# A change to a kernel

A Trainium2 kernel in raw Bass. Each change is traced through the code before it is run; then its result is given, and at the end why.

## The inputs

From the reference program:

~~~python
kernel_name = 'mk_flamingo_gated_d4_seqx_r8_b2e90d'
~~~

The reference program's inputs, by name, type and shape:

~~~text
x: float32 [8, 128, 128]
ctx_1024: float32 [8, 77, 128]
g_xattn: float32 [4]
g_ffn: float32 [4]
L0_xattn_W: float32 [128, 128]
L0_xattn_b: float32 [128]
L0_ffn_clip_x: float32 [1]
L0_ffn_clip_down: float32 [1]
L0_ffn_w_gate: float32 [352, 128]
L0_ffn_w_up: float32 [352, 128]
L0_ffn_w_down: float32 [128, 352]
L1_xattn_Wq: float32 [128, 128]
L1_xattn_bq: float32 [128]
L1_xattn_Wk: float32 [128, 128]
L1_xattn_bk: float32 [128]
L1_xattn_Wv: float32 [128, 128]
L1_xattn_bv: float32 [128]
L1_xattn_Wo: float32 [128, 128]
L1_xattn_bo: float32 [128]
L1_ffn_w_gate: float32 [512, 128]
L1_ffn_w_up: float32 [512, 128]
L1_ffn_w_down: float32 [128, 512]
L2_xattn_w_sim: float32 [384]
L2_xattn_b_sim: float32 [1]
L2_xattn_W_qv: float32 [512, 128]
L2_xattn_b_qv: float32 [128]
L2_ffn_w_gate: float32 [352, 128]
L2_ffn_w_up: float32 [352, 128]
L2_ffn_w_down: float32 [128, 352]
L3_xattn_w_q: float32 [128, 128]
L3_xattn_w_k: float32 [128, 128]
L3_xattn_w_v: float32 [128, 128]
L3_xattn_w_o: float32 [128, 128]
L3_ffn_W_in: float32 [128, 512]
L3_ffn_b_in: float32 [512]
L3_ffn_W_out: float32 [512, 128]
L3_ffn_b_out: float32 [128]
~~~

## The kernel

This version passes the check below. Parts that the changes do not touch are left out, as marked.

~~~python
from contextlib import ExitStack
import concourse.bass as bass
from concourse import mybir
F32 = mybir.dt.float32
BF16 = mybir.dt.bfloat16
ALU = mybir.AluOpType
ACT = mybir.ActivationFunctionType
AX = mybir.AxisListType
P = 128
B = 8
HB = B // 2
HT = HB * P
S = 77
# ... lines 14 to 16 left out
ROUND = 12582912.0
# ... lines 18 to 60 left out
def flamingo_stack(nc, x, ctx_in, g_xattn, g_ffn,
# ... lines 62 to 65 left out
    with ExitStack() as ctx:
# ... lines 67 to 84 left out
        ident = sb("ident", [P, P])
# ... lines 86 to 99 left out
        HQ = sb("HQ", [P, 4096])
# ... lines 101 to 116 left out
        PT = HQ[0:S + 1, 2816:2816 + B * P].rearrange("p (b t) -> p b t", b=B)
# ... lines 118 to 165 left out
        PTT = HQ[:, 0:2 * NCH * P].rearrange("p (u c t) -> p u c t", u=2, c=NCH)
# ... lines 167 to 171 left out
        WF1r = HQ
# ... lines 173 to 216 left out
        F4N = HQ[:, 0:2 * W4]
        F4A = HQ[:, 2 * W4:4 * W4]
# ... lines 219 to 238 left out
        SBK = [SB4[:, i, :] for i in range(4)]
        TB = [bank(f"TB{i}") for i in range(2)]
# ... lines 241 to 259 left out
        s_act_step = signal("act_step")
# ... lines 261 to 474 left out
        def _(eng):
            v = nc.gpsimd
            steps = [0]
            def step(ins):
                steps[0] += 1
                ins.then_inc(s_pool_step, 1)
            def settle():
                eng.wait_ge(s_pool_step, steps[0])
            step(v.memset(ident[:, :], 0.0))
# ... lines 484 to 490 left out
            step(v.affine_select(out=ident[:, :], in_=ident[:, :], compare_op=ALU.not_equal, fill=1.0,
                            base=0, pattern=[[-1, P]], channel_multiplier=1))
            settle()
            v.tensor_copy(identb[:, :], ident[:, :]).then_inc(s_consts, 1)
            v.tensor_scalar(centre[:, :], ident[:, :], -1.0 / P, None, ALU.add).then_inc(s_centre, 1)
# ... lines 496 to 561 left out
            for op in (ALU.add, ALU.subtract):
                for t in (win, wout):
                    step(v.tensor_tensor(t, t, rnd[:, :].to_broadcast([P, 4 * P]), op))
                settle()
            v.tensor_tensor(WOUTd[:, :, :], WOUT[:, :, :],
                            wouts[:, :].unsqueeze(2).to_broadcast([P, 4, P]), ALU.mult).then_inc(s_win_code, 1)
            rsqrt_and_guard(3, 0, 1e-5 / 127.0, s_f1_tiny)
            rsqrt_and_guard(3, 1, 1e-5 / 127.0, s_f1_tiny)
            eng.wait_ge(s_wf1_code, 1)
            v.memset(H2P[0][:, :, I0:384], 0.0).then_inc(s_pads, 1)
            block_keys(H3, KT3, KB3, hmask3, s_kb3, 4)
            rsqrt(4, 0)
            rsqrt(4, 1)
            eng.wait_ge(s_ld_qv, 32)
            add_bias(bqv, 2, z_count(4, 1))
            rsqrt_and_guard(5, 0, 1e-12, s_f4_tiny)
            def fp4_times_scale(n, dst, nb):
                k = (n % 2) * NB4
                eng.wait_ge(s_f4_r, n + 1)
                r = F4N[:, k * 16:(k + nb) * 16].rearrange("p (k s) -> p k s", s=16)
                m = f4s[:, k:k + nb]
                if len(dst.shape) == 4:
                    r = r.rearrange("p (b k) s -> p b k s", b=dst.shape[1])
                    m = m.rearrange("p (b k) -> p b k", b=dst.shape[1]).unsqueeze(3).to_broadcast(list(dst.shape))
                else:
                    m = m.unsqueeze(2).to_broadcast([P, nb, 16])
                v.tensor_tensor(dst, r, m, ALU.mult).then_inc(s_f4_done, 1)
            rsqrt_and_guard(5, 1, 1e-12, s_f4_tiny)
            fp4_times_scale(1, ZQ[:, HB:B, :].rearrange("p b (k s) -> p (b k) s", s=16), HB * P // 16)
            for q in range(3):
                if q == 2:
                    eng.wait_ge(s_h_ready, 22)
                    v.memset(H2P[1][:, :, I0:384], 0.0).then_inc(s_pads, 1)
                b = 2 * q % HB
                fp4_times_scale(2 + q, H2P[q // 2][:, b:b + 2, 0:I0].rearrange("p b (k s) -> p b k s", s=16), NB4)
            for l in range(6, 8):
                rsqrt(l, 0)
                rsqrt(l, 1)
            eng.wait_ge(s_x_ready, XR[7])
            eng.wait_ge(s_z_ready, z_count(7, 1))
            eng.wait_ge(s_tbo, 1)
            v.tensor_tensor(XB[:, :, :], X[:, :, :],
                            tbo[:, :].unsqueeze(1).to_broadcast([P, B, P]), ALU.add).then_inc(s_xb, 1)
        @block.scalar
        def _(eng):
            act = nc.scalar.activation
            def evac(dst, src, name):
                act(dst, src, ACT.Copy).then_inc(name, 1)
            eng.wait_ge(s_consts, 1)
            flat = VC1[:, :, :, :].rearrange("p b c k -> p (b c k)")
            evac(flat, zero[:, 0:1].to_broadcast(list(flat.shape)), s_v_zero)
            def half(t, g):
                return t[:, g * HB:(g + 1) * HB, :]
            def cols(bank_, n=P, count=HB):
                return bank_[:, 0:count * n].rearrange("p (b d) -> p b d", d=n)
            def z_transposed(l, g):
                eng.wait_ge(s_zt_psum, ZTN[l] + g + 1)
                evac(half(ZT, g), cols(TB[g]), s_zt)
            def context(g):
                eng.wait_ge(s_ct_psum, g + 1)
                evac(half(CT, g), TB[g][:, 0:HB * S].rearrange("p (b s) -> p b s", s=S), s_ct)
            def tokens(g):
                eng.wait_ge(s_zt_psum, g + 1)
                evac(half(ZT, g), cols(OB[g]), s_zt)
            def keyed(g):
                eng.wait_ge(s_ld_b0, 32)
                eng.wait_ge(s_tq_psum, g + 1)
                act(half(TQT, g), SBK[1 + g][:, 0:HB * S].rearrange("p (b s) -> p b s", s=S),
                    ACT.Identity, bias=b0col[:, 0:1]).then_inc(s_tqt, 1)
            def exponentials(g):
                eng.wait_ge(s_s_sub, g + 1)
                eng.wait_ge(s_rstd, g + 1)
                for b in range(g * HB, (g + 1) * HB):
                    act(PR[:, b, :], PR[:, b, :], ACT.Exp, scale=rstd[:, b:b + 1]).then_inc(s_a0_exp, 1)
            def first_values(g):
                eng.wait_ge(s_u0_psum, g + 1)
                evac(U0[0:S, g * HB:(g + 1) * HB, :], OB[g][0:S, :].rearrange("p (b d) -> p b d", d=P), s_u0)
            def probabilities(g):
                eng.wait_ge(s_pt_psum, g + 1)
                evac(half(PT, g), SBK[2 + g][0:S + 1, :].rearrange("p (b d) -> p b d", d=P), s_pt)
# ... lines 642 to 649 stand in the diff
            context(1)
            keyed(1)
            exponentials(0)
            tokens(1)
            first_values(0)
            first_values(1)
            eng.wait_ge(s_ld_small, 64)
            act(tg[:, :], gates[:, :], ACT.Tanh).then_inc(s_gates_act, 1)
            act(clip_e[:, :], clips[:, :], ACT.Exp, scale=-1.0).then_inc(s_gates_act, 1)
            probabilities(0)
            exponentials(1)
            rectified(0)
            eng.wait_ge(s_w3t_psum, 1)
            evac(W3T[:, :, :], cols(TB[0]), s_w3t)
            probabilities(1)
            def absolute_sums(k):
                eng.wait_ge(s_ld_f1, 48)
                act(WF1r[:, 512 * k:512 * (k + 1)], WF1[:, 4 * k:4 * k + 4, :].rearrange("p c d -> p (c d)"),
                    ACT.Abs, accum_out=wsum[:, k:k + 1]).then_inc(s_wf1_sum, 1)
            absolute_sums(0)
            rectified(1)
            nc.scalar.preload_act_table(ACT.Silu)
            absolute_sums(1)
            absolute_sums(2)
            for g, src in enumerate((TB[1], SBK[3])):
                eng.wait_ge(s_ct2_psum, g + 1)
                act(CR[:, g * HB:(g + 1) * HB, :],
                    src[0:1, 0:HB * S].rearrange("p (b s) -> p b s", s=S),
                    ACT.Identity, bias=bsim[0:1, 0:1]).then_inc(s_cr, 1)
            def copies(jobs, wait_name, first, name):
                for n, (dst, src) in enumerate(jobs):
                    eng.wait_ge(wait_name, first + n)
                    evac(dst, src, name)
            def z_transposed_for_codes(k, banks=TB):
                for g in range(2):
                    eng.wait_ge(s_zc_psum, k + g + 1)
                    evac(half(ZT, g), cols(banks[g]), s_zt_codes)
            for g in range(2):
                eng.wait_ge(s_kt_psum, g + 1)
                act(half(KT1, g), SBK[g][:, 0:HB * S].rearrange("p (b s) -> p b s", s=S),
                    ACT.Identity, bias=bk1[:, 0:1]).then_inc(s_kt, 1)
            eng.wait_ge(s_wf0_psum, 1)
            evac(WF0T[:, :, :], TBb[0][:, 0:6 * P].rearrange("p (c d) -> p c d", d=P), s_wf0t)
            z_transposed_for_codes(0, OB)
            eng.wait_ge(s_wf1_scale, 1)
            for k in range(2):
                act(WF1r[:, 512 * k:512 * (k + 1)], WF1[:, 4 * k:4 * k + 4, :].rearrange("p c d -> p (c d)"),
                    ACT.Copy, scale=wscale[:, k:k + 1], bias=ROUND).then_inc(s_wf1_sum, 1)
            eng.wait_ge(s_v_ones, 2)
            for g in range(2):
                eng.wait_ge(s_v_psum, g + 1)
                evac(V1[:, g * HB:(g + 1) * HB, :, 0:H1.e].rearrange("p b h e -> p (b h) e"),
                     OB[g][0:S, :].rearrange("p (k e) -> p k e", e=H1.e), s_v)
            act(bq1s[:, :], bq1[:, :], ACT.Copy, scale=float(H1.e) ** -0.5).then_inc(s_act_step, 1)
            for n in range(6):
                g, c = divmod(n, 3)
                r = I0C[c]
                if n == 0:
                    eng.wait_ge(s_f0_gs, 1)
                eng.wait_ge(s_gu, n + 1)
                act(SG[0:r, n * HT:(n + 1) * HT], SBK[2 * (n % 2)][0:r, :],
                    ACT.Silu, scale=gs0[0:r, c:c + 1]).then_inc(s_silu, 1)
                if n == 1:
                    eng.wait_ge(s_wf0_psum, 2)
                    evac(WD0T[:, 0:2, :], TBb[1][:, 0:2 * P].rearrange("p (c d) -> p c d", d=P), s_wf0t)
                    evac(WD0T[0:96, 2, :], TBb[1][0:96, 2 * P:3 * P], s_wf0t)
                if n == 2:
                    eng.wait_ge(s_wf0_psum, 3)
                    evac(wd0row[:, :], TB[1][:, 256:256 + P], s_wf0t)
                if n == 3:
                    act(WF1r[:, 1024:1536], WF1[:, 8:12, :].rearrange("p c d -> p (c d)"),
                        ACT.Copy, scale=wscale[:, 2:3], bias=ROUND).then_inc(s_wf1_sum, 1)
            eng.wait_ge(s_v_psum, 3)
            evac(V3[:, 0:HB, :, 0:H3.e].rearrange("p b h e -> p (b h) e"),
                 OB[1][0:S, :].rearrange("p (k e) -> p k e", e=H3.e), s_v)
            eng.wait_ge(s_wf1_round, 1)
            act(WF1c[:, :, :].rearrange("p c d -> p (c d)"), WF1r[:, 0:1536], ACT.Copy,
                bias=-ROUND).then_inc(s_wf1_code, 1)
            for n in range(6):
                r = I0C[n % 3]
# ... lines 730 to 733 left out
                act(HC[0:r, n * HT:(n + 1) * HT], HQ[0:r, n * HT:(n + 1) * HT],
                    ACT.Copy, bias=-ROUND).then_inc(s_h_code, 1)
# ... lines 736 to 746 left out
            def less_mean(l, g, batches=None):
                for b in batches or range(g * HB, (g + 1) * HB):
                    eng.wait_ge(s_ln_aggr, 2 * HB * l + b + 1)
                    act(Z[:, b, :], X[:, b, :], ACT.Identity, scale=-1.0,
                        bias=meanvar[:, b, 0:1]).then_inc(s_z_ready, 1)
            def attention(l, hd, qscale, qbias, obias, units_before, early=None, between=None, behind=None):
# ... lines 753 to 755 left out
                def queries(g):
                    eng.wait_ge(s_qt_psum, 2 * (l // 4) + g + 1)
                    src = cols((TB[0] if l == 2 else SBK[1], OB[1])[g])
                    if qbias is not None:
                        eng.wait_ge(s_act_step, 1)
                        act(half(QT, g), src, ACT.Identity, bias=qbias, scale=qscale).then_inc(s_qt, 1)
                    else:
                        act(half(QT, g), src, ACT.Copy, scale=qscale).then_inc(s_qt, 1)
# ... lines 764 to 769 left out
                for k in range(hd.units + 2):
                    n = units_before + k
                    if k < hd.units:
                        if l == 6:
                            eng.wait_ge(s_rstd, 2 * l + k // HB + 1)
                        for i in range(2):
                            eng.wait_ge(s_a_sub, 2 * n + i + 1)
                            part = SP[:, k % 2, hd.piece_at(i):hd.piece_at(i) + PIECE]
                            if l == 6:
                                act(part, part, ACT.Exp, scale=rstd[:, k:k + 1]).then_inc(s_a_exp, 1)
# ... lines 780 to 805 left out
                    if l == 2 and k == 0:
                        eng.wait_ge(s_wf2_n, 1)
                        act(W2A, W2N, ACT.Abs, scale=4194304.0).then_inc(s_wf2_abs, 1)
# ... lines 809 to 816 left out
            def silu1(b):
                eng.wait_ge(s_f1_gs, b // HB + 1)
                eng.wait_ge(s_gu, 6 + b + 1)
                act(SG[:, b * 512:(b + 1) * 512], SBK[2 * (b % 2)][:, :], ACT.Silu,
                    scale=gs1[:, b:b + 1]).then_inc(s_silu, 1)
            def scale1(n):
                eng.wait_ge(s_f1_cs, n + 1)
                for b in ((0, 1), (2, 3), (4, 5), (6,), (7,))[n]:
                    act(HQ[:, b * 512:(b + 1) * 512], H[:, b * 512:(b + 1) * 512], ACT.Copy,
                        scale=cs1[:, b:b + 1], bias=ROUND).then_inc(s_f1_q, 1)
            def codes1(b):
                eng.wait_ge(s_h1t_psum, b + 1)
                act(HC[:, b * 512:(b + 1) * 512], TB[b % 2][:, :], ACT.Copy,
# ... lines 830 to 870 left out
            def f4_abs(n, nb):
                at = slice(n % 2 * W4, n % 2 * W4 + nb * 16)
                eng.wait_ge(s_f4_n, n + 1)
                act(F4A[:, at], F4N[:, at], ACT.Abs, scale=4194304.0).then_inc(s_f4_abs, 1)
# ... lines 875 to 915 left out
            for n in range(8):
                g, c = divmod(n, 4)
                eng.wait_ge(s_gu, 22 + n + 1)
                act(H[:, n * HT:(n + 1) * HT], SBK[n % 4][:, :], ACT.Gelu,
                    scale=gs3[:, c:c + 1], bias=bin3[:, c:c + 1]).then_inc(s_gelu, 1)
            eng.wait_ge(s_f3_qi, 1)
            for n in range(4, 8):
                act(SG[:, n * HT:(n + 1) * HT], H[:, n * HT:(n + 1) * HT],
                    ACT.Copy, scale=qi[:, 3:4], bias=ROUND).then_inc(s_f3_q, 1)
        @block.vector
        def _(eng):
            v = nc.vector
            ts, tt, stt = v.tensor_scalar, v.tensor_tensor, v.scalar_tensor_tensor
            steps = [0]
            def step(ins):
                steps[0] += 1
                ins.then_inc(s_dve_step, 1)
                return steps[0]
            def settle():
                eng.wait_ge(s_dve_step, steps[0])
            def half(t, g):
                return t[:, g * HB:(g + 1) * HB, :]
            def hb(g):
                return slice(g * HB, (g + 1) * HB)
            def cols(bank_, n=P, count=HB):
                return bank_[:, 0:count * n].rearrange("p (b d) -> p b d", d=n)
            def absmax(dst, src, axis=AX.X):
                return v.tensor_reduce(dst, src, axis, ALU.max, apply_absolute_value=True)
            def mean_and_variance(g):
                settle()
                for b in range(g * HB, (g + 1) * HB):
                    v.bn_aggr(meanvar[:, b, :], stats[:, b, :]).then_inc(s_ln_aggr, 1)
            def stats_of(l, g, updates=None):
                if l == 0:
                    eng.wait_ge(s_ld_x[g], 16)
                else:
                    eng.wait_ge(s_x_ready, updates)
                for b in range(g * HB, (g + 1) * HB):
                    step(v.bn_stats(stats[:, b, :], X[:, b, :]))
                mean_and_variance(g)
            def normalise(l, g):
                eng.wait_ge(s_rstd, 2 * l + g + 1)
                for b in range(g * HB, (g + 1) * HB):
                    ts(Z[:, b, :], X[:, b, :], meanvar[:, b, 0:1], rstd[:, b:b + 1],
                       ALU.subtract, ALU.mult).then_inc(s_z_ready, 1)
            def layernorm(l, stats=True):
                for g in range(2):
                    if stats:
                        stats_of(l, g, XR[l])
                for g in range(2):
                    normalise(l, g)
            def global_max(k, src, axis):
                absmax(pm[:, 0:1], src, axis).then_inc(s_g_pm, 1)
                global_max_everywhere(k)
            def global_max_everywhere(k):
                eng.wait_ge(s_g_rows, k + 1)
                step(v.tensor_reduce(gm[:, k:k + 1], (SBK[1] if k == 0 else OB[0])[:, 0:P], AX.X, ALU.max))
                settle()
            WF2m = WF2[:, 0:48, :].rearrange("p (c k) s -> p c (k s)", c=6)
            for c in (2, 5):
                step(v.memset(WF0[96:P, c, :], 1.0))
                step(v.memset(WF2m[96:P, c, :], 1.0))
            step(v.memset(hm[:, :], 0.0))
            eng.wait_ge(s_consts, 1)
            for hd, mask in ((H1, hmask1), (H3, hmask3)):
                v.tensor_reduce(
           mask[:, :], ident[:, :].rearrange("p (q h e) -> p h q e", q=4, e=hd.e), AX.XY, ALU.add).then_inc(s_hmasks, 1)
            def softmax_in(g, n):
                eng.wait_ge(s_scores, n)
                step(v.tensor_reduce(mx[:, hb(g)], cols(SBK[g], S), AX.X, ALU.max))
                settle()
                tt(half(PR, g), cols(SBK[g], S),
                   mx[:, hb(g)].unsqueeze(2).to_broadcast([P, HB, S]), ALU.subtract).then_inc(s_s_sub, 1)
            def softmax_sum(g, n):
                if n <= 2:
                    eng.wait_ge(s_a0_exp, HB * n)
                else:
                    eng.wait_ge(s_s_exp, n - 2)
                return step(v.tensor_reduce(sm[:, hb(g)], half(PR, g), AX.X, ALU.add))
            def softmax_inverse(g, done):
                eng.wait_ge(s_dve_step, done)
                return step(v.reciprocal(rc[:, hb(g)], sm[:, hb(g)]))
            def softmax_times(g, done):
                eng.wait_ge(s_dve_step, done)
                tt(half(PN, g)[:, :, 0:S], half(PR, g),
                   rc[:, hb(g)].unsqueeze(2).to_broadcast([P, HB, S]), ALU.mult).then_inc(s_s_norm, 1)
            def softmax_out(g, n):
                softmax_times(g, softmax_inverse(g, softmax_sum(g, n)))
            def rounded_wd0():
                settle()
                step(ts(wd0s[:, :], wd0a[:, :], 1.0 / 127.0, None, ALU.mult))
                settle()
                ts(diag[:, :], ident[:, :], wd0s[:, 0:1], None, ALU.mult).then_inc(s_wf0_code, 1)
                step(v.reciprocal(wd0i[:, :], wd0s[:, :]))
                settle()
                step(ts(WD0q[:, :], WD0[:, :], wd0i[:, 0:1], None, ALU.mult))
                settle()
                ts(WD0c[:, 0:I0], WD0q[:, :], ROUND, ROUND, ALU.add, ALU.subtract).then_inc(s_wf0_code, 1)
            def added0(g):
                eng.wait_ge(s_gates_act, 2)
                eng.wait_ge(s_a0_relu, g + 1)
                stt(half(X, g), half(TMP, g), tg[:, 0:1], half(X, g), ALU.mult, ALU.add).then_inc(s_x_ready, 1)
# ... lines 1018 to 1023 stand in the diff
            eng.wait_ge(s_ld_f0, 80)
            step(absmax(wf0a[:, :], WF0[:, :, :]))
            settle()
            step(ts(wf0s[:, :], wf0a[:, :], 1.0 / 127.0, None, ALU.mult))
            settle()
            inverse_f0 = step(v.reciprocal(wf0i[:, :], wf0s[:, :]))
            softmax_out(1, 2)
            added0(0)
            eng.wait_ge(s_dve_step, inverse_f0)
            scaled_f0 = step(tt(WF0q[:, :, :], WF0[:, :, :], wf0i[:, :].unsqueeze(2).to_broadcast([P, 6, P]), ALU.mult))
            added0(1)
            step(v.tensor_scalar_add(clip_1[:, :], clip_e[:, :], 1.0))
            settle()
            step(v.reciprocal(sig[:, :], clip_1[:, :]))
            normalise(1, 0)
            eng.wait_ge(s_z_ready, z_count(1, 0))
            step(absmax(pm[:, 1:2], half(Z, 0), AX.XY))
            eng.wait_ge(s_dve_step, scaled_f0)
            ts(WF0c[:, :, :], WF0q[:, :, :], ROUND, ROUND, ALU.add, ALU.subtract).then_inc(s_wf0_code, 1)
            normalise(1, 1)
            eng.wait_ge(s_z_ready, z_count(1, 1))
            step(absmax(gm2[:, 0:1], half(Z, 1), AX.XY))
            settle()
            tt(pm[:, 0:1], gm2[:, 0:1], pm[:, 1:2], ALU.max).then_inc(s_g_pm, 1)
            step(absmax(wd0a[:, :], WD0[:, :]))
            eng.wait_ge(s_wf1_mean, 1)
            step(ts(wmean[:, :], SBK[2][:, 0:3], 1.0 / (I1 * P), 1e-5, ALU.mult, ALU.max))
            settle()
            v.reciprocal(wscale[:, :], wmean[:, :]).then_inc(s_wf1_scale, 1)
            global_max_everywhere(0)
            step(ts(qs[:, 0:1], gm[:, 0:1], sig[:, 0:1], 1.0 / 127.0, ALU.mult, ALU.mult))
            settle()
            step(v.reciprocal(qi[:, 0:1], qs[:, 0:1]))
            settle()
            for g in range(2):
                eng.wait_ge(s_zt_codes, g + 1)
                step(ts(half(TMP, g), half(ZT, g), qi[:, 0:1], 127.0, ALU.mult, ALU.min))
                settle()
                step(ts(half(ZQ, g), half(TMP, g), -128.0, ROUND, ALU.max, ALU.add))
                settle()
                ts(half(ZCT, g), half(ZQ, g), ROUND, None, ALU.subtract).then_inc(s_zct0, 1)
                if g == 0:
                    ts(gs0[:, :], wf0s[:, :], qs[:, 0:1], None, ALU.mult).then_inc(s_f0_gs, 1)
            rounded_wd0()
            for n in range(6):
                c = n % 3
                r = I0C[c]
                at = slice(n * HT, (n + 1) * HT)
                eng.wait_ge(s_silu, n + 1)
                eng.wait_ge(s_f0_gs, 1)
                stt(H[0:r, at], SBK[2 * (n % 2) + 1][0:r, :], gs0[0:r, 3 + c:4 + c], SG[0:r, at],
                    ALU.mult, ALU.mult).then_inc(s_h_ready, 1)
                eng.wait_ge(s_h_ready, n + 1)
                step(absmax(hm[0:r, n:n + 1], H[0:r, at]))
            settle()
            absmax(pm[:, 0:1], hm[:, 0:6], AX.X).then_inc(s_g_pm, 1)
            eng.wait_ge(s_wf1_sum, 6)
            ts(WF1r[:, 0:1536], WF1r[:, 0:1536], ROUND + 1.0, ROUND - 1.0, ALU.min, ALU.max).then_inc(s_wf1_round, 1)
            global_max_everywhere(1)
            step(ts(qs[:, 1:2], gm[:, 1:2], sig[:, 1:2], 1.0 / 127.0, ALU.mult, ALU.mult))
            settle()
            step(v.reciprocal(qi[:, 1:2], qs[:, 1:2]))
            step(ts(hscale[:, 0:1], qs[:, 1:2], tg[:, 4:5], None, ALU.mult))
            settle()
            def scaled(n):
                r = I0C[n % 3]
                return step(ts(SG[0:r, n * HT:(n + 1) * HT], H[0:r, n * HT:(n + 1) * HT], qi[:r, 1:2], 127.0,
                               ALU.mult, ALU.min))
            def rounded(n, scaled_done):
                r = I0C[n % 3]
                eng.wait_ge(s_dve_step, scaled_done)
                ts(HQ[0:r, n * HT:(n + 1) * HT], SG[0:r, n * HT:(n + 1) * HT], -128.0, ROUND,
                   ALU.max, ALU.add).then_inc(s_f0_q, 1)
            done = scaled(0)
            for n in range(6):
                after = scaled(n + 1) if n < 5 else None
                if n == 0:
                    eng.wait_ge(s_wf1_code, 1)
                rounded(n, done)
                done = after
            eng.wait_ge(s_wf0t, 4)
            for g in range(2):
# ... lines 1106 to 1109 left out
                tt(half(X, g), half(TMP, g), half(X, g), ALU.add).then_inc(s_x_ready, 1)
# ... lines 1111 to 1113 left out
            def attention(l, hd, units_before, first_half, behind, between):
# ... lines 1115 to 1123 left out
                def divide(u):
# ... lines 1125 to 1132 left out
                    tt(ON[:, 0:hd.ub, :].rearrange("p b (h e) -> p (b h) e", e=hd.e), o[:, :, 0:hd.e],
                       rcu[:, 0:k].unsqueeze(2).to_broadcast([P, k, hd.e]), ALU.mult).then_inc(s_a_on, 1)
                def maxima_and_differences(u):
# ... lines 1136 to 1144 left out
                    def less(i, top_done):
                        eng.wait_ge(s_dve_step, top_done)
                        at = hd.piece_at(i)
                        tt(SP[:, u % 2, at:at + PIECE].rearrange("p (j h s) -> p j h s", j=rows, s=S),
# ... lines 1149 to 1214 left out
            def z_times(g, done):
                eng.wait_ge(s_dve_step, done)
                return step(tt(half(ZQ, g), half(Z, g), qi1[:, hb(g)].unsqueeze(2).to_broadcast([P, HB, P]), ALU.mult))
# ... lines 1218 to 1239 left out
            def inner1(b):
                eng.wait_ge(s_silu, 6 + b + 1)
                tt(H[:, b * 512:(b + 1) * 512], SBK[2 * (b % 2) + 1][:, :],
# ... lines 1243 to 1258 left out
            def out_factors1(g):
                step(tt(co1[:, hb(g)], hr1[:, hb(g)], ut1[:, hb(g)], ALU.mult))
# ... lines 1261 to 1342 left out
            def z_times_hq(g):
                eng.wait_ge(s_hqt, g + 1)
                tt(half(ZHT, g), half(HQT, g), half(ZT, g), ALU.mult).then_inc(s_zht, 1)
# ... lines 1346 to 1383 left out
            def fp4_z_scale(n):
                eng.wait_ge(s_rstd, 10 + n + 1)
                return step(tt(by_token(f4s, n), by_token(f4m, n), per_token(rstd, n), ALU.mult))
# ... lines 1387 to 1390 left out
            def fp4_numbers(n, done):
# ... lines 1392 to 1394 left out
                tt(F4N[:, at.start * 16:at.stop * 16].rearrange("p (k s) -> p k s", s=16), src,
# ... lines 1396 to 1431 left out
            tt(half(ZQ, 0).rearrange("p b (k s) -> p (b k) s", s=16),
# ... lines 1433 to 1443 left out
            scale = fp4_scale(2, top)
            inverse = fp4_inverse(2, scale)
# ... lines 1446 to 1448 left out
            for q in range(1, 4):
                top = fp4_top(2 + q)
                scale = fp4_scale(2 + q, top)
                inverse = fp4_inverse(2 + q, scale)
# ... lines 1453 to 1461 left out
            for i in range(2):
                at = W4 + i * I0
                tt(H2P[1][:, 2 + i, 0:I0].rearrange("p (k s) -> p k s", s=16),
# ... lines 1465 to 1481 left out
            tt(pm[:, 0:1], gm2[:, 0:1], pm[:, 1:2], ALU.max).then_inc(s_g_pm, 1)
# ... lines 1483 to 1503 left out
            def code3(n):
                ts(HQ[:, n * HT:(n + 1) * HT], SG[:, n * HT:(n + 1) * HT], ROUND, None,
# ... lines 1506 to 1525 left out
        def _(eng):
# ... lines 1527 to 1538 left out
            def transpose_z(l, g, n, src=None, name=s_z_ready, sig=s_zt_psum, banks=TB):
                eng.wait_ge(name, n)
                for i, b in halves(g):
                    last = tr(banks[g][:, i * P:(i + 1) * P], (src or Z)[:, b, :], ident[:, :])
                last.then_inc(sig, 1)
            def context(g):
                eng.wait_ge(s_ld_ctx[g], 16)
                for i, b in halves(g):
                    last = tr(TB[g][:, i * S:(i + 1) * S], C[:, b, :], ident[0:S, 0:S])
# ... lines 1548 to 1563 left out
            def transpose_p(g, n, rows=S):
                eng.wait_ge(s_s_norm, n)
                for i, b in halves(g):
                    last = tr(SBK[2 + g][0:rows, i * P:(i + 1) * P], PN[:, b, 0:rows], ident[:, :])
# ... lines 1568 to 1579 left out
            tr(SBK[0][:, 0:P], W0[:, :], ident[:, :])
# ... lines 1581 to 1596 left out
            for k in range(4):
                last = tr(TB[0][:, k * P:(k + 1) * P], W3raw[:, k, :], ident[:, :])
# ... lines 1599 to 1619 left out
            def global_max(k):
                eng.wait_ge(s_g_pm, k + 1)
                mm((SBK[1] if k == 0 else OB[0])[:, 0:P], pm[:, 0:1].to_broadcast([P, P]), ident[:, :],
# ... lines 1623 to 1674 left out
            for c in range(4):
                last = tr(SBK[0][:, c * P:(c + 1) * P], WIN[:, c, :], ident[:, :])
# ... lines 1677 to 1700 left out
            def attention(l, hd, wq, wo, kb, kname, vc, vname, vcount, units_before, x_before, behind=None):
# ... lines 1702 to 1736 left out
                def transpose_probabilities(u):
                    n = units_before + u
                    for t, (k0, k1) in enumerate(GROUPS):
# ... lines 1740 to 1744 left out
                        for k in range(k0, k1):
                            last = tr(TB[(3 * n + t) % 2][:, (k - k0) * P:(k - k0 + 1) * P],
                                      SP[:, u % 2, k * P:(k + 1) * P], ident[:, :])
# ... lines 1748 to 1771 left out
                def transpose_heads(u):
# ... lines 1773 to 1776 left out
                    for i in range(hd.ub):
                        last = tr((OB if u < hd.units - 1 else TB)[1][:, i * P:(i + 1) * P], ON[:, i, :], ident[:, :])
# ... lines 1779 to 1842 left out
            def transpose_h1(b):
# ... lines 1844 to 1848 left out
                for c in range(4):
                    last = tr(TB[b % 2][:, c * P:(c + 1) * P], HQ[:, b * 512 + c * P:b * 512 + (c + 1) * P],
                              ident[:, :])
# ... lines 1852 to 1914 left out
            tr(TB[0][0:B, 0:P], mxc[:, :], ident[:, :]).then_inc(s_bt_row, 1)
# ... lines 1916 to 1919 left out
            tr(TB[1][:, 0:B], bt[:, :], ident[0:B, 0:B]).then_inc(s_bt_col, 1)
# ... lines 1921 to 1947 left out
            for c in range(6):
                last = tr(SBK[2 + c // 4][:, (c % 4) * P:(c % 4 + 1) * P], WF2Q[:, c * P:(c + 1) * P], ident[:, :])
# ... lines 1950 to 1952 left out
            for c in range(3):
                r = I0C[c]
                last = tr(OB[0][0:r, c * P:(c + 1) * P], WF2Q[:, (6 + c) * P:(6 + c) * P + r], ident[:, :])
            last.then_inc(s_wf2_psum, 1)
            eng.wait_ge(s_win_code, 1)
            for c in range(4):
                last = tr(OB[1][:, c * P:(c + 1) * P], WIN[:, c, :], ident[:, :])
# ... lines 1960 to 1990 left out
            def last_of_f2(b):
# ... lines 1992 to 2005 left out
                for c in range(3):
                    last = tr(TB[b % 2][:, c * P:(c + 1) * P], H2P[b // HB][:, b % HB, c * P:(c + 1) * P], ident[:, :])
# ... lines 2008 to 2041 left out
            for c in range(4):
# ... lines 2043 to 2045 left out
                for i in range(HB):
                    last = mm(OB[0][:, i * P:(i + 1) * P], HQ[:, c * HT + i * P:c * HT + (i + 1) * P],
# ... lines 2048 to 2050 left out
            for i in range(HB):
                for c in range(4):
                    at = (4 + c) * HT + i * P
                    last = mm((OB[1], TB[0])[i // 2][:, i % 2 * P:(i % 2 + 1) * P], HQ[:, at:at + P], WOUTd[:, c, :],
# ... lines 2055 to 2077 left out
~~~

## The check

Each version is built for the chip and then run in the instruction-level simulator with its race detector on. The run must end, and the outputs must be finite and agree with the reference within bounds. A version can fail by a data race, a semaphore race, a deadlock, NaN or inf, wrong values, a read of memory that it has not written, or a refusal by the build. The simulator fills memory that was never written with NaN and refuses most reads of bytes that still belong to an earlier tile.

## Change 1, to the kernel above

~~~diff
--- before.py
+++ after.py
@@ -642,8 +642,22 @@
             def rectified(g):
                 eng.wait_ge(s_a0_o, g + 1)
                 act(half(TMP, g), cols(OB[g]), ACT.Relu).then_inc(s_a0_relu, 1)
+            J8 = HQ[:, :].bitcast(mybir.dt.int8)
+            J16 = HQ[:, :].bitcast(mybir.dt.int16)
+            U8 = HQ[:, :].bitcast(mybir.dt.uint8)
+            B8 = HQ[:, :].bitcast(BF16)
             tokens(0)
             context(0)
+            act(J8[:, 13000:13077], TB[0][:, 0:S], ACT.Copy, scale=2.0).then_inc(s_act_step, 1)
+            eng.wait_ge(s_act_step, 1)
+            act(J16[:, 7200:7277], TB[0][:, 0:S], ACT.Copy, scale=2.0).then_inc(s_act_step, 1)
+            eng.wait_ge(s_act_step, 2)
+            act(B8[:, 7800:7877], J8[:, 13000:13077], ACT.Copy).then_inc(s_act_step, 1)
+            eng.wait_ge(s_act_step, 3)
+            act(B8[:, 7800:7877], J8[:, 13000:13154].rearrange("p (n two) -> p n two", two=2)[:, :, 1], ACT.Copy, scale=256.0).then_inc(s_act_step, 1)
+            eng.wait_ge(s_act_step, 4)
+            act(B8[:, 7800:7877], U8[:, 13000:13154].rearrange("p (n two) -> p n two", two=2)[:, :, 0], ACT.Copy).then_inc(s_act_step, 1)
+            eng.wait_ge(s_act_step, 5)
             eng.wait_ge(s_w0t_psum, 1)
             evac(W0TC[:, :], SBK[0][:, 0:2 * P], s_w0t)
             keyed(0)
@@ -1018,6 +1032,24 @@
                 stats_of(1, g, g + 1)
             stats_of(0, 0)
             softmax_in(0, 1)
+            J8 = HQ[:, :].bitcast(mybir.dt.int8)
+            J16 = HQ[:, :].bitcast(mybir.dt.int16)
+            U8 = HQ[:, :].bitcast(mybir.dt.uint8)
+            B8 = HQ[:, :].bitcast(BF16)
+            step(ts(J8[:, 12000:12077], SBK[0][:, 0:S], 2.0, None, ALU.mult))
+            settle()
+            step(tt(J8[:, 12000:12077], SBK[0][:, 0:S], ident[:, 0:S], ALU.mult))
+            settle()
+            step(ts(J16[:, 7000:7077], SBK[0][:, 0:S], 2.0, None, ALU.mult))
+            settle()
+            step(v.tensor_copy(B8[:, 7600:7677], J8[:, 12000:12077]))
+            settle()
+            step(v.tensor_copy(B8[:, 7600:7677], U8[:, 14000:14154].rearrange("p (n two) -> p n two", two=2)[:, :, 0]))
+            settle()
+            step(ts(B8[:, 7600:7677], J8[:, 14000:14154].rearrange("p (n two) -> p n two", two=2)[:, :, 1], 256.0, None, ALU.mult))
+            settle()
+            step(ts(B8[:, 7600:7677], J8[:, 12000:12077], 1.0, -1.0, ALU.min, ALU.max))
+            settle()
             stats_of(0, 1)
             softmax_out(0, 1)
             softmax_in(1, 2)
~~~

### Trace

1. The diff, in order.
 - ACT: views `J8`, `J16`, `U8`, `B8` over `HQ`.
 - ACT, after `context(0)`: five activations. Two read `TB[0][:, 0:77]` and three read `HQ`; all write `HQ`. Each increments `s_act_step`, with waits for 1 to 5.
 - DVE, after `softmax_in(0, 1)`: the same views and seven ops. Three read `SBK[0][:, 0:77]` and one of those also reads `ident`; the rest read `HQ`. All write `HQ`, each followed by `settle()`.

2. Shapes. `HQ` is `[P, 4096]` F32, so 16384 bytes per partition, 16384 one-byte or 8192 two-byte columns.
 - DVE: `J8[12000:12077]` is bytes 12000-12077; `J16[7000:7077]` is 14000-14154; `B8[7600:7677]` is 15200-15354.
 - ACT: `J8[13000:13077]` is 13000-13077; `J16[7200:7277]` is 14400-14554; `B8[7800:7877]` is 15600-15754.
 - All are in bounds. Two-byte starts are even, which meets the Trainium skill's SBUF rule that an operand starts at a multiple of its element size. The ACT and DVE ranges are disjoint.

3. Are the operands legal? The narrow writes land in SBUF, so the whole-word rule for narrow PSUM writes does not apply. The `tt` has one PSUM input, `SBK[0]`, and one SBUF input, `ident`. VectorE and ScalarE may both read PSUM. The `rearrange` of 154 columns into (77, 2) is exact, and index 0 or 1 leaves a stride of two bytes on one-byte data, with partitions still in dim 0. No illegal operand shows.

4. Who wrote the PSUM sources? `tr(TB[g][:, i * S:(i + 1) * S], C[:, b, :], ident[0:S, 0:S])` fills 128 partitions of `TB[0]`, and `context(0)` waits `s_ct_psum` for 1 first. `SBK[0]` is read after `softmax_in(0, 1)` waited `s_scores`, and that function itself reads all `[P, 4, 77]` of it. `ident` is ready, since DVE waited `s_consts` earlier. All are written before use.

5. Can PE overwrite `TB[0]` while the new ACT reads run? `context(0)` raises `s_ct` before them, so a PE write gated only by `s_ct` would be unordered. The printed next write to that bank is the `W3raw` transpose, after the `W0` transpose into `SBK[0]`. `evac(W0TC...)` comes after the new wait for 5, and `keyed(0)` needs a PE product that follows it. PE lines 1581 to 1596 are left out; they are where `W0TC` would be consumed, before the `W3raw` transposes. The printed order shows no earlier write to `TB[0]`; `context(1)` uses `TB[1]`. No race follows from the printed lines.

6. Can PE overwrite `SBK[0]` while DVE reads it? The subtraction in `softmax_in(0, 1)` raises `s_s_sub` to 1 before the new reads. The group-1 scores use `SBK[1]`; `transpose_p` uses `SBK[2 + g]`, and for group 0 waits `s_s_norm`, which `softmax_out(0, 1)` raises after all seven ops settled. Later `SBK[0]` users, such as the keys of layer 2 and the `WIN` transposes, come well after. ACT read `SBK[0]` for `W0TC` before the scores existed. No printed overlap.

7. Do the writes damage live `HQ` data? `PT` is `HQ[0:78, 2816:3840]`, bytes 11264 to 15360. It is written by `probabilities(0)`, which waits `s_pt_psum`; PE produces that after `s_s_norm`, so after the DVE ops, and ACT itself is past its wait for 5. `PT` is rewritten over all of rows 0 to 77 per half before use. `WF1r` uses bytes 0 to 6144, later. Bytes 15600-15754 lie outside `PT`; no printed early owner exists, though alias lines 101 to 116 are left out.

8. DVE chain by hand. Each op is a `step`, and each `settle` waits for the full count, so the second `J8` write follows the first, the `B8` overwrites are ordered, and `U8[14000:14154]` reads exactly the 154 bytes that `J16[7000:7077]` wrote. Reading `J8[12000:12077]` finds all 77 bytes. This closes.

9. ACT chain. The waits 1 to 5 order the five ops. The third reads bytes 13000-13077, which were written. The fourth and fifth read from `J8[13000:13154]` and `U8[13000:13154]`, yet only 13000-13077 were written; the `J16` result sits at 14400. Odd bytes 13077 to 13153 and even bytes 13078 to 13152 have no printed earlier writer. Does that fail? The fill is NaN, but one-byte integer operands have no NaN encoding: each fill byte reads as a finite number, at most 255 or, times 256, 32768 in magnitude. The bf16 result is finite and nothing reads it under that name. A checker that tracks written bytes for SBUF rather than NaN values would refuse it; the stated mechanism is the NaN fill. `HQ` is a single raw tensor, so no earlier tile is visible here. It stays a real risk, not a certain failure.

10. `s_act_step` was raised once, by `act(bq1s...)`, and `queries` waits for 1 before using `qbias`. It now stands at 5 before that activation, so the wait no longer proves `bq1s` written. Is the read otherwise ordered? After `bq1s`, ACT issues the six Silu activations; DVE waits `s_silu`, makes `H`, and the residual reaches the next layer's `s_qt_psum`, which `queries` waits for. The Trainium skill's PSUM page states that ScalarE's queue is strict FIFO. The counted waits here, such as `rounded(n, done)` with a later step outstanding, also rest on increments arriving in issue order. So a Silu increment arrives behind the `bq1s` one, and the chain covers it. All increments of this semaphore come from ACT in one order, so no cross-engine semaphore race appears, and a surplus cannot starve a wait for 1.

11. Deadlock and values. DVE and ACT wait only on their own just-issued ops, so no cycle is added. Scratch results feed nothing. Narrow conversions of values out of range affect only scratch.

12. Weighing. The riskiest access is the odd and even byte read of 13077-13153, closed by its one-byte integer dtype, under which the NaN fill is finite and unused. Next are the weakened `s_act_step` wait, covered by the Silu to `s_qt_psum` chain, and the `TB[0]` reads, whose order rests partly on left-out PE lines. The forecast is a pass, with an unwritten-read refusal as the main alternative.

Verdict before the run: it passes the check (chance of passing: 60 in 100).

### Result

The version read memory that it had not written, or went out of bounds.

~~~text
RuntimeError: Attempt to read data for sbuf tensor HQ (id: 35) accessed memory that's partially uninitialized
~~~

## Trying a fix

Step 9 found it: the `HQ` read called partially uninitialized is ACT's `J8[:, 13000:13154]`, then `U8[:, 13000:13154]`, with only 13000-13077 written. Both must split the `J16[:, 7200:7277]` result, bytes 14400-14554. DVE's pairs match. Step 10's stale wait becomes 6.

~~~diff
--- before.py
+++ after.py
@@ -655,7 +655,7 @@
             act(B8[:, 7800:7877], J8[:, 13000:13077], ACT.Copy).then_inc(s_act_step, 1)
             eng.wait_ge(s_act_step, 3)
-            act(B8[:, 7800:7877], J8[:, 13000:13154].rearrange("p (n two) -> p n two", two=2)[:, :, 1], ACT.Copy, scale=256.0).then_inc(s_act_step, 1)
+            act(B8[:, 7800:7877], J8[:, 14400:14554].rearrange("p (n two) -> p n two", two=2)[:, :, 1], ACT.Copy, scale=256.0).then_inc(s_act_step, 1)
             eng.wait_ge(s_act_step, 4)
-            act(B8[:, 7800:7877], U8[:, 13000:13154].rearrange("p (n two) -> p n two", two=2)[:, :, 0], ACT.Copy).then_inc(s_act_step, 1)
+            act(B8[:, 7800:7877], U8[:, 14400:14554].rearrange("p (n two) -> p n two", two=2)[:, :, 0], ACT.Copy).then_inc(s_act_step, 1)
             eng.wait_ge(s_act_step, 5)
             eng.wait_ge(s_w0t_psum, 1)
@@ -772,5 +772,5 @@
                     src = cols((TB[0] if l == 2 else SBK[1], OB[1])[g])
                     if qbias is not None:
-                        eng.wait_ge(s_act_step, 1)
+                        eng.wait_ge(s_act_step, 6)
                         act(half(QT, g), src, ACT.Identity, bias=qbias, scale=qscale).then_inc(s_qt, 1)
                     else:
~~~

Each split now reads exactly the 154 bytes that the 77 two-byte elements filled, and the wait for 2 already stands between them. The wait for 6 counts five scratch activations and `bq1s`, all issued before `queries`, so it can be met. What remains is a race or an overlap that the early stop hid: the `TB[0]` reads or an `HQ` alias in left-out lines. The printed order speaks against both, so a pass is likely. Chance of passing: 80 in 100.

The patched version passed the check.

The run confirms that the two moved reads find written bytes; the patched version was not run on a chip. The patch cures the fault and gives up no op. "Both must split" the `J16` result is too strong: reads kept inside the written `J8` bytes, such as `13000:13076`, would also name only written bytes, with the output cut to 38 elements to match. "Each split now reads exactly the 154 bytes" is loose: each reads 77 alternate bytes, and the two together read the 154. The wait for 6 was not tested alone; it is not proven needed, and left-out lines may hold other users of `s_act_step`.

## Why change 1 failed

The rule comes from the check: a read of memory that the version has not written can be refused, whatever its element type. Before the change these one-byte views did not exist, and the printed users of `HQ` read what their own writers had filled.

Only the checker objects, by the code: any byte is a finite integer, and no printed line reads the scratch result. Not run on a chip.

The trace in hindsight. Step 9 went wrong. It found the exact gap, then discounted it because "one-byte integer operands have no NaN encoding". It named a checker that tracks written bytes, but set it aside because "the stated mechanism is the NaN fill". The check lists "a read of memory that it has not written" as a failure of its own, beside NaN, so the printed text with step 9's own arithmetic gave the result. Step 12 repeats the error by naming the integer dtype as what closes the access.

Step 10 leans on ScalarE's "strict FIFO"; the page says it of the queue, and part of the step rests on what the passing code does elsewhere. Its observation stands: `queries` waits `s_act_step` for 1, which the added increments meet early. The patched version waits for 6 there.

Step 8's range `14000:14154` is right: the DVE reads there take alternate bytes, all of them written.

To carry over. For a read through a bitcast view, list in bytes what its access pattern names and check that earlier writes filled all of it; an integer dtype does not excuse an unwritten byte in this simulator.
